# A change to a kernel

A Trainium2 kernel in Tile. Each change is traced through the code before it is run; then its result is given, and at the end why.

## The inputs

From the reference program:

~~~python
kernel_name = 'mk_gnn_preln_d1_gnn_r8_c1a144'
def setup_inputs(seed: int=0):
    np.random.seed(seed)
    _w = jnp.asarray
    def _rec_inputs():
        import jax
        import jax.numpy as jnp
        _gk = jax.random.key(seed)
        x = -0.0005121 + 1.001 * jax.random.normal(jax.random.fold_in(_gk, 1), (12500, 64), jnp.float32)
        _s = jax.random.randint(jax.random.fold_in(_gk, 2), (200000,), 0, 12500, jnp.int32)
        _d = jax.random.randint(jax.random.fold_in(_gk, 3), (200000,), 0, 12500, jnp.int32)
        _loop = jnp.arange(12500, dtype=jnp.int32)
        src = jnp.concatenate([_s, _d, _loop])
        dst = jnp.concatenate([_d, _s, _loop])
        _o = jnp.argsort(dst, stable=True)
        src = src[_o]
        dst = dst[_o]
        edge_attr_32 = -9.77346e-05 + 0.999888 * jax.random.normal(jax.random.fold_in(_gk, 12), (412500, 32), jnp.float32)
        return (x, src, dst, edge_attr_32)
    x, src, dst, edge_attr_32 = _rec_inputs()
    def _L0_gnn_setup():
        import jax, jax.numpy as jnp
        import numpy as np
        N_NODES = 6250
        N_EDGES = 200000
        NODE_DIM = 64
        EDGE_DIM = 32
        UNITS = 64
        def _glorot(key, shape):
            fan_in, fan_out = (shape[0], shape[1])
            lim = jnp.sqrt(6.0 / (fan_in + fan_out))
            return jax.random.uniform(key, shape, jnp.float32, -lim, lim)
        key = jax.random.key(seed)
        ks = jax.random.split(key, 16)
        msg_in = 2 * NODE_DIM + EDGE_DIM
        upd_in = NODE_DIM + UNITS
        return {'node_features': jax.random.normal(ks[0], (N_NODES, NODE_DIM), jnp.float32), 'edge_features': jax.random.normal(ks[1], (N_EDGES, EDGE_DIM), jnp.float32), 'senders': jax.random.randint(ks[2], (N_EDGES,), 0, N_NODES, jnp.int32), 'receivers': jnp.sort(jax.random.randint(ks[3], (N_EDGES,), 0, N_NODES, jnp.int32)), 'W1': _glorot(ks[4], (msg_in, UNITS)), 'b1': jnp.zeros((UNITS,), jnp.float32), 'W2': _glorot(ks[5], (UNITS, UNITS)), 'b2': jnp.zeros((UNITS,), jnp.float32), 'Wa1': _glorot(ks[6], (msg_in, UNITS)), 'ba1': jnp.zeros((UNITS,), jnp.float32), 'Wa2': _glorot(ks[7], (UNITS, 1)), 'ba2': jnp.zeros((1,), jnp.float32), 'Wu1': _glorot(ks[8], (upd_in, UNITS)), 'bu1': jnp.zeros((UNITS,), jnp.float32), 'Wu2': _glorot(ks[9], (UNITS, UNITS)), 'bu2': jnp.zeros((UNITS,), jnp.float32)}
    _L0_gnn_all = _L0_gnn_setup()
    _L0_gnn_in = {k: v for k, v in _L0_gnn_all.items() if k in ('W1', 'b1', 'W2', 'b2', 'Wa1', 'ba1', 'Wa2', 'ba2', 'Wu1', 'bu1', 'Wu2', 'bu2')}
    del _L0_gnn_all
    return {'x': x, 'src': src, 'dst': dst, 'edge_attr_32': edge_attr_32, 'L0_gnn_W1': _L0_gnn_in['W1'], 'L0_gnn_b1': _L0_gnn_in['b1'], 'L0_gnn_W2': _L0_gnn_in['W2'], 'L0_gnn_b2': _L0_gnn_in['b2'], 'L0_gnn_Wa1': _L0_gnn_in['Wa1'], 'L0_gnn_ba1': _L0_gnn_in['ba1'], 'L0_gnn_Wa2': _L0_gnn_in['Wa2'], 'L0_gnn_ba2': _L0_gnn_in['ba2'], 'L0_gnn_Wu1': _L0_gnn_in['Wu1'], 'L0_gnn_bu1': _L0_gnn_in['bu1'], 'L0_gnn_Wu2': _L0_gnn_in['Wu2'], 'L0_gnn_bu2': _L0_gnn_in['bu2']}
~~~

## The kernel

This version passes the check below. Parts that the changes do not touch are left out, as marked.

~~~python
from contextlib import ExitStack
import concourse.bass as bass
import concourse.tile as tile
from concourse import bass_isa, mybir
from concourse._compat import with_exitstack
from concourse.masks import make_identity
F32 = mybir.dt.float32
I32 = mybir.dt.int32
AF = mybir.ActivationFunctionType
ALU = mybir.AluOpType
AX = mybir.AxisListType
ENG = mybir.EngineType
PSUM = bass.MemoryType.PSUM
DRAM = bass.MemoryType.DRAM
P = 128
D = 64
DE = 32
U = 64
C = 2 * U
S1 = U + 1
K = 8
G = 16
R = 32
SHIFT = 8
W = R + SHIFT
WR = 64
H = K // 2
E2 = H * P
B = 4
NQ = 4
TABLES = 4
EPS = 1e-5
NEG = -3.0e38
BIG = 3.0e38
WHY = "a receiver's number; windows past the last node are padded"
@with_exitstack
def gnn_kernel(ctx: ExitStack, tc: tile.TileContext, n_edges, x, src, dst, dst_row, first, edge,
               W1, b1, W2, b2, Wa1, ba1, Wa2, ba2, Wu1, bu1, Wu2, bu2, out):
    nc = tc.nc
    NB = x.shape[0] // P
    T = src.shape[1]
    NG = T // K
    NP = NB * P
    CB = 14 if NB % 14 == 0 else 1
    full = n_edges // P
    const = ctx.enter_context(tc.tile_pool(name="const", bufs=1))
    dram = ctx.enter_context(tc.tile_pool(name="dram", bufs=1, space=DRAM))
    ts_d = dram.tile([NP, C], F32, name="ts_d")
    tr_d = dram.tile([NP + WR, C], F32, name="tr_d")
    hT_d = dram.tile([D, NB, P], F32, name="hT_d")
    bu_d = dram.tile([U, NB, P], F32, name="bu_d")
    xb_d = dram.tile([NP, D], F32, name="xb_d")
    ident = const.tile([P, P], F32, name="ident")
    make_identity(nc, ident)
    w_node = const.tile([D + 1, 2 * C + U], F32, name="w_node")
    nc.vector.memset(w_node[D:D + 1, C:2 * C], 0.0)
    nc.sync.dma_start(w_node[:D, 0:U], Wa1[0:D, :])
    nc.sync.dma_start(w_node[:D, U:C], W1[0:D, :])
    nc.sync.dma_start(w_node[D:D + 1, 0:U], ba1[None, :])
    nc.sync.dma_start(w_node[D:D + 1, U:C], b1[None, :])
    nc.scalar.dma_start(w_node[:D, C:C + U], Wa1[D:2 * D, :])
    nc.scalar.dma_start(w_node[:D, C + U:2 * C], W1[D:2 * D, :])
    nc.scalar.dma_start(w_node[:D, 2 * C:], Wu1[0:D, :])
    nc.scalar.dma_start(w_node[D:D + 1, 2 * C:], bu1[None, :])
    nc.vector.tensor_scalar(w_node[:, 0:2 * C], w_node[:, 0:2 * C], 0.5, None, op0=ALU.mult)
    we = const.tile([P, C], F32, name="we")
    nc.vector.memset(we, 0.0)
    for r in (0, 64, 96):
        nc.scalar.dma_start(we[r:r + DE, 0:U], Wa1[2 * D:, :])
        nc.scalar.dma_start(we[r:r + DE, U:], W1[2 * D:, :])
    nc.vector.tensor_scalar(we, we, 0.5, None, op0=ALU.mult)
    src_sb = const.tile([P, T], I32, name="src_sb")
    base_sb = const.tile([1, NG + 1], I32, name="base_sb")
    nc.scalar.dma_start(base_sb[:, :NG], first)
    def across(ap, n, name, dtype=F32, parts=P):
        t = const.tile([parts, n], dtype, name=name)
        nc.scalar.dma_start(t, bass.AP(tensor=ap.tensor, offset=ap.offset, ap=[[0, parts], [1, n]]))
        return t
    wa2 = across(Wa2, U, "wa2")
    ba2_c = across(ba2, 1, "ba2_c")
    bu2_r = across(bu2, D, "bu2_r")
    w2b = const.tile([S1, U], F32, name="w2b")
    nc.scalar.dma_start(w2b[:U, :], W2)
    nc.scalar.dma_start(w2b[U:S1, :], b2[None, :])
    wu1a = const.tile([U, U], F32, name="wu1a")
    nc.scalar.dma_start(wu1a, Wu1[D:, :])
    wu2 = const.tile([U, D], F32, name="wu2")
    nc.scalar.dma_start(wu2, Wu2)
    iota_w = const.tile([P, 2, W], F32, name="iota_w")
    nc.gpsimd.iota(iota_w, pattern=[[-SHIFT, 2], [1, W]], base=0, channel_multiplier=0,
                   allow_small_or_imprecise_dtypes=True)
    iota_p = const.tile([P, 1], F32, name="iota_p")
# ... lines 93 to 95 left out
    real = const.tile([P, K], F32, name="real")
# ... lines 97 to 99 left out
    unreal = const.tile([P, K], F32, name="unreal")
    nc.vector.tensor_scalar(unreal, real, 1.0, BIG, op0=ALU.subtract, op1=ALU.mult)
    zero = const.tile([P, P], F32, name="zero")
    nc.vector.memset(zero, 0.0)
    nc.scalar.dma_start(tr_d[NP:, :], zero[:WR, :])
    dloc = const.tile([P, T], F32, name="dloc")
    bj = const.tile([WR, NG, 2], F32, name="bj")
    far = const.tile([P, 3], F32, name="far")
    wrong = const.tile([P, 1], I32, name="wrong")
    gather = ctx.enter_context(tc.tile_pool(name="gather", bufs=8))
    with tc.tile_pool(name="node1", bufs=1) as node1, \
            tc.tile_pool(name="node", bufs=2) as node, \
            tc.tile_pool(name="node_ps", bufs=2, space=PSUM) as node_ps:
        x_v = x.rearrange("(p b) d -> p b d", b=NB)
        xcs = []
        for c in range(0, NB, CB):
            xc = node.tile([P, CB, D], F32, name="xc", bufs=3)
# ... lines 117 to 119 left out
        dst_sb = node1.tile([P, T], I32, name="dst_sb")
        nc.sync.dma_start(dst_sb, dst)
        base_p = node1.tile([P, NG], I32, name="base_p")
        nc.sync.dma_start(base_p, bass.AP(tensor=first.tensor, offset=first.offset,
                                          ap=[[0, P], [1, NG]]))
        hT = node1.tile([D + 1, NB, P], F32, name="hT")
        nc.gpsimd.memset(hT[D:D + 1], 1.0)
        def windows():
            nc.vector.tensor_tensor(dloc.rearrange("p (g k) -> p g k", k=K),
                                    dst_sb.rearrange("p (g k) -> p g k", k=K),
                                    base_p[:, :, None].to_broadcast([P, NG, K]), ALU.subtract)
            last4 = dloc.rearrange("p (g k) -> p g k", k=K)[:, :, H:]
            nc.vector.tensor_scalar(last4, last4, -float(SHIFT), None, op0=ALU.add)
            for h in range(2):
                nc.vector.tensor_scalar(bj[:, :, h], base_p[:WR, :], iota_p[:WR], float(SHIFT * h),
                                        op0=ALU.add, op1=ALU.add)
            fall = node1.tile([P, NG - 1], F32, name="fall")
            nc.vector.tensor_tensor(fall, base_p[:, :NG - 1], base_p[:, 1:], ALU.subtract)
            nc.vector.tensor_reduce(far[:, 2:3], fall, AX.X, ALU.max)
        for c in range(0, NB, CB):
# ... lines 140 to 142 left out
            mean = node.tile([P, CB], F32, name="mean")
            nc.vector.tensor_reduce(mean, xc, AX.X, ALU.add)
            nc.vector.tensor_scalar(mean, mean, 1.0 / D, None, op0=ALU.mult)
            xm = node.tile([P, CB, D], F32, name="xm")
            nc.vector.tensor_tensor(xm, xc, mean[:, :, None].to_broadcast([P, CB, D]), ALU.subtract)
            sq = node.tile([P, CB, D], F32, name="sq")
            nc.scalar.activation(sq, xm, AF.Square)
            rstd = node.tile([P, CB], F32, name="rstd")
# ... lines 151 to 154 left out
            h = node.tile([P, CB, D], F32, name="h")
            nc.vector.scalar_tensor_tensor(h, xm, 0.0, rstd[:, :, None].to_broadcast([P, CB, D]),
                                           op0=ALU.max, op1=ALU.mult)
            ts = node.tile([P, CB, C], F32, name="ts")
            for b in range(0, CB, 4):
                n = min(4, CB - b)
                pt = node_ps.tile([D, 4, P], F32, name="pt")
                for i in range(n):
                    nc.tensor.transpose(pt[:, i, :], h[:, b + i, :], ident)
                nc.vector.tensor_copy(hT[:D, c + b:c + b + n, :], pt[:, :n, :])
                pn = node_ps.tile([P, 4, C], F32, name="pn")
                for i in range(n):
                    nc.tensor.matmul(pn[:, i, :], hT[:, c + b + i, :], w_node[:, 0:C],
                                     start=True, stop=True)
                nc.scalar.copy(ts[:, b:b + n, :], pn[:, :n, :])
            nc.sync.dma_start(ts_d.rearrange("(p b) f -> p b f", b=NB)[:, c:c + CB, :], ts)
            nc.scalar.dma_start(hT_d[:, c:c + CB, :], hT[:D, c:c + CB, :])
        for c in range(0, NB, CB):
            tr = node.tile([P, CB, C], F32, name="tr")
            for b in range(0, CB, 4):
                n = min(4, CB - b)
                pn = node_ps.tile([P, 4, C], F32, name="pn")
                for i in range(n):
                    tc.keep_in_program_order(
                        nc.tensor.matmul(pn[:, i, :], hT[:, c + b + i, :], w_node[:, C:2 * C],
                                         start=True, stop=True))
                nc.vector.tensor_copy(tr[:, b:b + n, :], pn[:, :n, :])
            nc.scalar.dma_start(tr_d[:NP, :].rearrange("(p b) f -> p b f", b=NB)[:, c:c + CB, :], tr)
    one_pass(tc, n_edges, locals())
    again = nc.values_load(wrong[0:1, 0:1], min_val=0, max_val=1,
                           skip_runtime_bounds_check_because="it is the outcome of a comparison")
    with tc.If(again > 0):
        general(tc, n_edges, locals(), dst)
def node_bias(tc, b, v, work, ps):
    nc = tc.nc
    NB, w_node = v["NB"], v["w_node"]
    n = min(4, NB - b)
    hb = work.tile([D + 1, 4, P], F32, name="hb")
    nc.vector.memset(hb[D:, :, :], 1.0)
    nc.sync.dma_start(hb[:D, :n, :], v["hT_d"][:, b:b + n, :])
    pb = ps.tile([P, 4, P], F32, name="mt")
    nc.tensor.matmul(pb[:U, :n, :], w_node[:, 2 * C:], hb[:, :n, :], start=True, stop=True)
    bu = work.tile([U, 4, P], F32, name="bu")
    nc.scalar.copy(bu[:, :n, :], pb[:U, :n, :])
    nc.sync.dma_start(v["bu_d"][:, b:b + n, :], bu[:, :n, :])
def node_rest(tc, b, v, work):
    nc = tc.nc
    NB = v["NB"]
    n = min(4, NB - b)
    xt = work.tile([P, 4, P], F32, name="hb")[:, :n, :D]
    nc.sync.dma_start(xt, v["x"].rearrange("(p b) d -> p b d", b=NB)[:, b:b + n, :])
    nc.vector.tensor_tensor(xt, xt, v["bu2_r"][:, None, :].to_broadcast([P, n, D]), ALU.add)
    nc.sync.dma_start(v["xb_d"].rearrange("(p b) d -> p b d", b=NB)[:, b:b + n, :], xt)
def one_pass(tc, n_edges, v):
    nc = tc.nc
    NB, T, NG, NP, CB = (v[k] for k in ("NB", "T", "NG", "NP", "CB"))
    ident, iota_w, bj, dloc, src_sb, base_sb, real, unreal, far, wrong = (
        v[k] for k in ("ident", "iota_w", "bj", "dloc", "src_sb", "base_sb", "real", "unreal",
                       "far", "wrong"))
    ts_d, tr_d, bu_d, edge, dst_row = (v[k] for k in ("ts_d", "tr_d", "bu_d", "edge", "dst_row"))
    wa2, ba2_c, w2b, wu1a, wu2, we, gather = (
        v[k] for k in ("wa2", "ba2_c", "w2b", "wu1a", "wu2", "we", "gather"))
    ACTS, WINS, AHEAD = 8, 3, 2
    starts = list(range(0, NG - 1, B)) + [NG - 1]
    NS = len(starts)
    batch = [sum(1 for i in starts if i <= g) - 1 for g in range(NG)]
    size = [e - i for i, e in zip(starts, starts[1:] + [NG])]
    pin = tc.keep_in_program_order
    with ExitStack() as ctx:
        keep = ctx.enter_context(tc.tile_pool(name="keep", bufs=1))
        sums = keep.tile([P, NP + W], F32, name="sums")
        nmax = keep.tile([P, NS + 1], F32, name="nmax")
        nc.vector.memset(nmax[:, 0:1], BIG)
        scale = keep.tile([P, NS], F32, name="scale")
        total = keep.tile([P, 1], F32, name="total")
        nc.vector.memset(total, 0.0)
        start = keep.tile([P, 1], F32, name="start")
        nc.vector.memset(start[0:U], 0.0)
        nc.vector.memset(start[U:], BIG)
        wu2h = keep.tile([P, 2, D], F32, name="wu2h")
        nc.vector.memset(wu2h, 0.0)
        for h in range(2):
            nc.scalar.dma_start(wu2h[h * U:(h + 1) * U, h, :], wu2)
        nc.vector.tensor_scalar(wu2h, wu2h, 0.5, None, op0=ALU.mult)
        w2u = keep.tile([S1, U], F32, name="w2u")
        acts = [keep.tile([P, K, S1], F32, name=f"acts{i}") for i in range(ACTS)]
        for a in acts:
            nc.vector.memset(a[:, :, U:S1], 1.0)
        wins = [keep.tile([P, 2, 2, C], F32, name=f"wins{i}") for i in range(WINS)]
        for w in wins:
            nc.vector.memset(w, 0.0)
            for r in range(2):
                rows = slice(WR + r * DE, WR + (r + 1) * DE)
                nc.vector.tensor_copy(w[rows, :, r, :], we[rows, None, :].to_broadcast([DE, 2, C]))
        with tc.tile_pool(name="work2", bufs=2) as work2, \
                tc.tile_pool(name="small", bufs=3) as small, \
                tc.tile_pool(name="pre_ps", bufs=AHEAD + 1, space=PSUM) as pre_ps, \
                tc.tile_pool(name="one_ps", bufs=1, space=PSUM) as one_ps:
            pes, gss, lgs, ps_, psums, sps, pps, ohs, ees, mts = ({} for _ in range(10))
            w2t_ps = one_ps.tile([P, 4, P], F32, name="mt")[:U, 0, :S1]
            nc.tensor.transpose(w2t_ps, w2b, ident[:S1, :S1])
            w2t = small.tile([U, S1], F32, name="w2t", bufs=1)
            nc.vector.tensor_copy(w2t, w2t_ps)
            w2u_ps = one_ps.tile([P, 4, P], F32, name="mt")[:S1, 0, :U]
# ... lines 259 to 261 left out
            tr_w = bass.AP(tensor=tr_d.tensor, offset=tr_d.offset,
                           ap=[[C, NP + WR - SHIFT], [SHIFT * C, 2], [1, C]])
            def registers(g, engine, at):
                n = min(NQ, NG - g)
                _, regs = nc.values_load_multi_w_load_instructions(
                    base_sb[0:1, g:g + n], engines=[engine], min_val=0, max_val=NP - 1,
                    skip_runtime_bounds_check_because=WHY)
                for i in range(n):
                    at[g + i] = regs[i]
            def load(g):
# ... lines 272 to 274 left out
                gs = gss[g] = gather.tile([P, K, C], F32, name="gs")
# ... lines 276 to 279 left out
                if g % NQ == 0:
                    n = min(NQ, NG - g) * E2
                    eo = work2.tile([P, NQ, E2], F32, name="eo")
                    db = work2.tile([WR, NQ, E2], I32, name="db")
                    for i in range(g, min(g + NQ, NG)):
                        ees[i] = eo[:, i - g, :], db[:, i - g, :]
                    nc.sync.dma_start(eo.rearrange("p g e -> p (g e)")[WR:, :n],
                                      edge[:, g * E2:g * E2 + n])
                    for r in range(2):
                        nc.sync.dma_start(
                            db.rearrange("p g e -> p (g e)")[r * R:(r + 1) * R, :n],
                            bass.AP(tensor=dst_row.tensor, offset=dst_row[r:r + 1, g * E2:].offset,
                                    ap=[[0, R], [1, n]]))
                eo, db = ees.pop(g)
                win = wins[g % WINS]
                for r in range(2):
                    nc.sync.dma_start(win[r * R:(r + 1) * R, :, r, :],
                                      tr_w[bass.ds(at_sp[g], R), :, :])
                pin(nc.vector.tensor_tensor(
                    eo[:WR, :].rearrange("p (h e) -> p h e", h=2),
                    db.rearrange("p (h e) -> p h e", h=2),
                    bj[:, g, :, None].to_broadcast([WR, 2, E2 // 2]), ALU.is_equal))
                pe = pes[g] = pre_ps.tile([P, K, C], F32, name="pe")
                for q in range(H):
                    pin(nc.tensor.matmul(pe[:, 2 * q:2 * q + 2, :], eo[:, q * P:(q + 1) * P],
                                         win[:, q // 2, :, :], start=True, stop=True))
            def begin(g):
                pin(nc.vector.tensor_tensor(gss[g], pes[g], gss[g], ALU.add))
                pin(nc.scalar.activation(pes[g], gss[g], AF.Tanh))
            def end(g):
                s = batch[g]
                if g == starts[s]:
                    lgs[s] = small.tile([P, B * K], F32, name="lg")
                gs, th = gss.pop(g), pes.pop(g)
                pin(nc.vector.scalar_tensor_tensor(acts[g % ACTS][:, :, 0:U], th[:, :, U:C], 1.0,
                                                   gs[:, :, U:C], op0=ALU.add, op1=ALU.mult))
                att = work2.tile([P, K, U], F32, name="att")
                pin(nc.vector.scalar_tensor_tensor(att, th[:, :, 0:U], 1.0, gs[:, :, 0:U],
                                                   op0=ALU.add, op1=ALU.mult))
                pin(nc.vector.tensor_tensor(att, att, wa2[:, None, :].to_broadcast([P, K, U]),
                                            ALU.mult))
                k = (g - starts[s]) * K
                pin(nc.vector.tensor_reduce(lgs[s][:, k:k + K], att, AX.X, ALU.add))
                if g == starts[s] + size[s] - 1:
                    mts[s] = top(s)
            def top(s):
                n = size[s] * K
                lg = lgs[s]
                pin(nc.vector.tensor_tensor(lg[:, :n], lg[:, :n], ba2_c.to_broadcast([P, n]), ALU.add))
                if s == NS - 1:
                    pin(nc.vector.tensor_tensor(lg[:, n - K:n], lg[:, n - K:n], real, ALU.mult))
                    pin(nc.vector.tensor_tensor(lg[:, n - K:n], lg[:, n - K:n], unreal, ALU.add))
                mx = small.tile([P, 1], F32, name="mx")
                pin(nc.vector.tensor_reduce(mx, lg[:, :n], AX.X, ALU.max))
                mt = one_ps.tile([P, 4, P], F32, name="mt")[:, 0, :]
                pin(nc.tensor.transpose(mt, mx.to_broadcast([P, P]), ident))
                return mt
            def weigh(s):
                n = size[s] * K
                gm = small.tile([P, 1], F32, name="gm")
                pin(nc.vector.tensor_reduce(gm, mts.pop(s), AX.X, ALU.max, negate=True))
                pin(nc.vector.tensor_tensor(nmax[:, s + 1:s + 2], gm, nmax[:, s:s + 1], ALU.min))
                fall = small.tile([P, 1], F32, name="fall")
                pin(nc.vector.tensor_tensor(fall, nmax[:, s + 1:s + 2], nmax[:, s:s + 1], ALU.subtract))
                pin(nc.scalar.activation(scale[:, s:s + 1], fall, AF.Exp))
                p = ps_[s] = small.tile([P, B * K], F32, name="p")
                psum = small.tile([P, 1], F32, name="psum")
                pin(nc.scalar.activation(p[:, :n], lgs.pop(s)[:, :n], AF.Exp, bias=nmax[:, s + 1:s + 2],
                                         accum_out=psum))
                psums[s] = psum
            def same(g):
                oh = ohs[g] = work2.tile([P, K, W], F32, name="oh")
                pin(nc.vector.tensor_tensor(
                    oh.rearrange("p (h k) w -> p h k w", h=2),
                    dloc[:, g * K:(g + 1) * K].rearrange("p (h k) -> p h k", h=2)[:, :, :, None]
                    .to_broadcast([P, 2, H, W]),
                    iota_w[:, :, None, :].to_broadcast([P, 2, H, W]), ALU.is_equal))
            def by_node(g):
                k = (g - starts[batch[g]]) * K
                wt = work2.tile([P, K, W], F32, name="wt")
                pin(nc.vector.tensor_tensor(
                    wt, ohs.pop(g), ps_[batch[g]][:, k:k + K, None].to_broadcast([P, K, W]), ALU.mult))
                sp = sps[g] = one_ps.tile([S1, W], F32, name="sp")
                for j in range(K):
                    pin(nc.tensor.matmul(sp, acts[g % ACTS][:, j, :], wt[:, j, :],
                                         start=j == 0, stop=j == K - 1))
            def out_of(g):
                sp = sps[g]
                ss = sps[g] = work2.tile([S1, W], F32, name="ss")
                pin(nc.scalar.copy(ss, sp))
            def project(g):
                pp = pps[g] = one_ps.tile([P, 4, P], F32, name="mt")[:U, 0, :W]
                pin(nc.tensor.matmul(pp, w2u, sps.pop(g), start=True, stop=True))
            def put(g):
                if g % NQ == 0:
                    registers(g, ENG.DVE, at_dve)
# ... lines 376 to 378 left out
                if g == starts[s]:
                    pin(nc.vector.scalar_tensor_tensor(here, here, scale[:U, s:s + 1], pp,
                                                       op0=ALU.mult, op1=ALU.add))
                else:
                    pin(nc.vector.tensor_tensor(here, here, pp, ALU.add))
                pin(nc.vector.tensor_copy(sums[U:, bass.ds(at_dve[g], W)],
                                          nmax[U:, s + 1:s + 2].to_broadcast([P - U, W])))
            at, weighed = [None, None], [0]
            def weigh_upto(s):
                while weighed[0] <= s:
                    weigh(weighed[0])
                    weighed[0] += 1
            def sum_up(g):
                one, two = at
                if one is not None:
                    out_of(one)
                yield
                if two is not None:
                    put(two)
                yield
                if one is not None:
                    project(one)
                if g is not None:
                    s = batch[g]
                    weigh_upto(s)
                    same(g)
                    if g == starts[s]:
                        pin(nc.vector.scalar_tensor_tensor(total, total, scale[:, s:s + 1],
                                                           psums.pop(s), op0=ALU.mult, op1=ALU.add))
                    by_node(g)
                at[:] = g, one
                yield
            for g in range(AHEAD):
                load(g)
            done = 0
            for g in range(NG):
                more = None
                if done <= g - B - 1 and g < NG - 1 or g == NG - 2 and done < starts[batch[g]]:
                    more, done = sum_up(done), done + 1
                begin(g)
                if more:
                    next(more)
                if g < 4:
                    w = -(-(NP + W) // 4)
                    piece = sums[:, g * w:min((g + 1) * w, NP + W)]
                    pin(nc.scalar.activation(piece, start.to_broadcast([P, piece.shape[1]]), AF.Copy))
                if more:
                    next(more)
                if g + AHEAD < NG:
                    load(g + AHEAD)
                if more:
                    next(more)
                end(g)
                if batch[g] and g == starts[batch[g]]:
                    weigh_upto(batch[g] - 1)
                if g >= NG - 3:
                    upto = starts[batch[g]] - 1 if g == NG - 3 else g + 1
                    for i in list(range(done, upto)) + [None, None] * (g > NG - 3):
                        for _ in sum_up(i):
                            pass
                    done = max(done, upto)
                if g == min(30, NG):
                    pin(nc.vector.tensor_reduce(far[:, 0:1], dloc, AX.X, ALU.max))
                    pin(nc.vector.tensor_scalar(far[:, 0:1], far[:, 0:1], -float(R - 1), None,
                                                op0=ALU.add))
                if g == min(40, NG):
                    pin(nc.vector.tensor_reduce(far[:, 1:2], dloc, AX.X, ALU.min, negate=True))
                if g >= 16 and g // 4 - 4 < -(-NB // 4):
                    if g % 4 == 2:
                        node_bias(tc, (g // 4 - 4) * 4, v, work2, one_ps)
                    elif g % 4 == 0:
                        node_rest(tc, (g // 4 - 4) * 4, v, work2)
        with tc.tile_pool(name="upd1", bufs=1) as upd1, \
                tc.tile_pool(name="upd", bufs=3) as work, \
                tc.tile_pool(name="upd_ps", bufs=3, space=PSUM) as upd_ps:
            xb_v = v["xb_d"].rearrange("(p b) d -> p b d", b=NB)
            out_v = v["out"].rearrange("(p b) d -> p b d", b=NB)
            sv = sums[:, :NP].rearrange("f (p b) -> f b p", b=NB)
            last = nmax[:, NS:NS + 1]
            ones = upd1.tile([P, P], F32, name="ones")
            nc.vector.memset(ones, 1.0)
            all_ps = upd_ps.tile([P, P], F32, name="worst_ps", bufs=1)
            nc.tensor.matmul(all_ps[:, 0:1], ones, total, start=True, stop=True)
            inv = upd1.tile([P, 1], F32, name="inv")
            nc.vector.reciprocal(inv, all_ps[:, 0:1])
            assert NB % 2 == 0
            for c in range(0, NB, 2 * H):
                n = min(H, (NB - c) // 2)
                bu = work.tile([P, H, P], F32, name="bu_in")
                for h in range(2):
                    nc.sync.dma_start(bu[h * U:(h + 1) * U, :n, :], bu_d[:, c + h * n:c + (h + 1) * n, :])
                xb = work.tile([P, 2 * H, D], F32, name="xb")
                nc.sync.dma_start(xb[:, :2 * n, :], xb_v[:, c:c + 2 * n, :])
                fac = work.tile([U, 2 * H, P], F32, name="fac", bufs=2)
                nc.scalar.activation(fac[:, :2 * n, :], sv[U:, c:c + 2 * n, :], AF.Exp, bias=last[U:],
                                     scale=-1.0)
                uT = work.tile([P, H, P], F32, name="uT")
                for h in range(2):
                    cols = slice(h * n, (h + 1) * n)
                    nc.vector.scalar_tensor_tensor(
                        uT[h * U:(h + 1) * U, :n, :], sv[:U, c + h * n:c + (h + 1) * n, :], inv[:U],
                        fac[:, cols, :], op0=ALU.mult, op1=ALU.mult)
                nc.vector.tensor_tensor(uT[:, :n, :], uT[:, :n, :], bu[:, :n, :], ALU.add)
                th = work.tile([P, H, P], F32, name="th", bufs=2)
                nc.scalar.activation(th[:, :n, :], uT[:, :n, :], AF.Tanh, scale=0.5)
                nc.vector.scalar_tensor_tensor(uT[:, :n, :], th[:, :n, :], 1.0, uT[:, :n, :],
                                               op0=ALU.add, op1=ALU.mult)
                po = upd_ps.tile([P, H, 2, D], F32, name="po")
                for i in range(n):
                    nc.tensor.matmul(po[:, i, :, :], uT[:, i, :], wu2h, start=True, stop=True)
                res = work.tile([P, 2 * H, D], F32, name="res")
                nc.vector.tensor_tensor(res[:, :2 * n, :].rearrange("p (h i) d -> p i h d", h=2),
                                        po[:, :n, :, :],
                                        xb[:, :2 * n, :].rearrange("p (h i) d -> p i h d", h=2), ALU.add)
                nc.sync.dma_start(out_v[:, c:c + 2 * n, :], res[:, :2 * n, :])
            worst = upd1.tile([P, 1], F32, name="worst")
            nc.vector.tensor_reduce(worst, far, AX.X, ALU.max)
            worst_ps = upd_ps.tile([P, P], F32, name="worst_ps", bufs=1)
            nc.tensor.transpose(worst_ps, worst.to_broadcast([P, P]), ident)
            nc.vector.tensor_reduce(worst, worst_ps, AX.X, ALU.max)
            two = [work.tile([P, 2 * H, D], F32, name="res") for _ in range(3)]
            for t in two:
                nc.vector.tensor_scalar(t[:, 0, 0:1], worst, 0.0, None, op0=ALU.is_gt)
            nc.vector.tensor_tensor(two[0][:, 0, 0:1], two[0][:, 0, 0:1], two[1][:, 0, 0:1], ALU.max)
            nc.vector.tensor_tensor(wrong, two[0][:, 0, 0:1], two[2][:, 0, 0:1], ALU.max)
def general(tc, n_edges, v, dst):
    nc = tc.nc
    NB, T, NG, NP, CB, full = (v[k] for k in ("NB", "T", "NG", "NP", "CB", "full"))
    ident, src_sb, ts_d, tr_d, edge, dram = (
        v[k] for k in ("ident", "src_sb", "ts_d", "tr_d", "edge", "dram"))
    wa2, ba2_c, bu2_r, w2b, wu1a, wu2, bu_d, w_edge = (
        v[k] for k in ("wa2", "ba2_c", "bu2_r", "w2b", "wu1a", "wu2", "bu_d", "we"))
    with ExitStack() as ctx:
        keep = ctx.enter_context(tc.tile_pool(name="keep_g", bufs=1))
        act_d = dram.tile([P, T, S1], F32, name="act_d")
        sum_d = [dram.tile([NP + P, S1], F32, name=f"sum_d{r}") for r in range(TABLES)]
        before = keep.tile([P, P], F32, name="before")
        nc.vector.memset(before, 1.0)
        nc.gpsimd.affine_select(before, before, pattern=[[-1, P]], compare_op=ALU.is_gt, fill=0.0,
                                base=0, channel_multiplier=1)
        spare = keep.tile([P, 1], F32, name="spare")
        nc.gpsimd.iota(spare, pattern=[[0, 1]], base=NP, channel_multiplier=1,
                       allow_small_or_imprecise_dtypes=True)
        dst_sb = keep.tile([P, T], I32, name="dst_g")
        nc.sync.dma_start(dst_sb, dst)
        dstf = keep.tile([P, T], F32, name="dstf")
        nc.vector.tensor_copy(dstf, dst_sb)
        logit = keep.tile([P, T], F32, name="logit")
        zero = keep.tile([P, 9 * S1], F32, name="zero_g")
        nc.vector.memset(zero, 0.0)
        rows = (NP + P) // P
        for r in range(TABLES):
            flat = sum_d[r].rearrange("(p b) f -> p (b f)", p=P)
            for b in range(0, rows, 9):
                n = min(9, rows - b) * S1
                nc.scalar.dma_start(flat[:, b * S1:b * S1 + n], zero[:, :n])
        with tc.tile_pool(name="bu_g", bufs=2) as work, \
                tc.tile_pool(name="bu_g_ps", bufs=2, space=PSUM) as bu_ps:
            for b in range(0, NB, 4):
                node_bias(tc, b, v, work, bu_ps)
        with tc.tile_pool(name="gather_g", bufs=2) as gather, \
                tc.tile_pool(name="edge_g", bufs=2) as work, \
                tc.tile_pool(name="edge_g_ps", bufs=2, space=PSUM) as edge_ps:
            for g in range(0, T, G):
                ng = min(G, T - g)
                et = work.tile([DE, 2, G // 2 * P], F32, name="et")
# ... lines 545 to 547 left out
                act = work.tile([P, G, S1], F32, name="act")
                nc.vector.memset(act[:, :, U:S1], 1.0)
                for k in range(0, ng, K):
                    gs = gather.tile([P, K, C], F32, name="gs_g")
                    gd = gather.tile([P, K, C], F32, name="gd_g")
# ... lines 553 to 558 left out
                    pe = edge_ps.tile([P, K, C], F32, name="pe_g")
# ... lines 560 to 566 left out
                    att = work.tile([P, K, U], F32, name="att_g")
# ... lines 568 to 576 left out
        top = keep.tile([P, 1], F32, name="top")
        nc.vector.tensor_reduce(top, logit, AX.X, ALU.max)
        top_all = keep.tile([P, 1], F32, name="top_all")
        nc.gpsimd.partition_all_reduce(top_all, top, P, bass_isa.ReduceOp.max)
        nc.vector.tensor_scalar(top_all, top_all, -1.0, None, op0=ALU.mult)
        nc.scalar.activation(logit, logit, AF.Exp, bias=top_all)
        total = keep.tile([P, 1], F32, name="total_g")
        nc.vector.tensor_reduce(total, logit, AX.X, ALU.add)
        inv = keep.tile([P, 1], F32, name="inv_g")
        nc.gpsimd.partition_all_reduce(inv, total, P, bass_isa.ReduceOp.add)
        nc.vector.reciprocal(inv, inv)
        with tc.tile_pool(name="sums_g", bufs=2) as work, \
                tc.tile_pool(name="sums_g_ps", bufs=2, space=PSUM) as sums_ps:
            for g in range(0, T, G):
                ng = min(G, T - g)
                act = work.tile([P, G, S1], F32, name="act")
                nc.sync.dma_start(act[:, :ng, :], act_d[:, g:g + ng, :])
                for k in range(0, ng, K):
                    t = g + k
                    mine = dstf[:, t:t + K]
                    row = sums_ps.tile([P, K, P], F32, name="row")
                    for j in range(K):
                        nc.tensor.transpose(row[:, j, :], dstf[:, t + j:t + j + 1].to_broadcast([P, P]), ident)
                    same = work.tile([P, K, P], F32, name="same")
                    nc.vector.tensor_tensor(same, row, mine[:, :, None].to_broadcast([P, K, P]), ALU.is_equal)
                    weight = work.tile([P, K, P], F32, name="weight")
# ... lines 603 to 605 left out
                    later = work.tile([P, K], F32, name="later")
                    nc.vector.tensor_reduce(later, same, AX.X, ALU.max)
                    away = work.tile([P, K], F32, name="away")
                    nc.vector.tensor_scalar(away, mine, -1.0, spare, op0=ALU.mult, op1=ALU.add)
                    nc.vector.tensor_tensor(away, away, later, ALU.mult)
                    to = work.tile([P, K], I32, name="to")
                    nc.vector.tensor_tensor(to, away, mine, ALU.add)
                    ps = sums_ps.tile([P, K, P], F32, name="ps_g")
# ... lines 614 to 616 left out
                    sm = work.tile([P, K, S1], F32, name="sm")
# ... lines 618 to 626 left out
        with tc.tile_pool(name="upd_g", bufs=2) as work, \
                tc.tile_pool(name="upd_g_ps", bufs=2, space=PSUM) as upd_ps:
            for c in range(0, NB, CB):
                part = work.tile([P, TABLES, CB, S1], F32, name="part")
# ... lines 631 to 634 left out
                xc = work.tile([P, CB, D], F32, name="xc_g")
                nc.sync.dma_start(xc, x_v[:, c:c + CB, :])
                res = work.tile([P, CB, D], F32, name="res_g")
                for b in range(0, CB, 4):
                    n = min(4, CB - b)
                    pa = upd_ps.tile([S1, 4, P], F32, name="pa")
                    for i in range(n):
                        nc.tensor.transpose(pa[:, i, :], part[:, 0, b + i, :], ident)
                    sT = work.tile([S1, 4, P], F32, name="sT")
                    nc.vector.tensor_copy(sT[:, :n, :], pa[:, :n, :])
                    pg = upd_ps.tile([U, 4, P], F32, name="pg")
                    nc.tensor.matmul(pg[:, :n, :], w2b, sT[:, :n, :], start=True, stop=True)
                    aT = work.tile([U, 4, P], F32, name="aT")
                    nc.vector.tensor_scalar(aT[:, :n, :], pg[:, :n, :], inv[:U], None, op0=ALU.mult)
                    pu = upd_ps.tile([U, 4, P], F32, name="pu_g")
                    nc.tensor.matmul(pu[:, :n, :], wu1a, aT[:, :n, :], start=True, stop=True)
                    uT = work.tile([U, 4, P], F32, name="uT_g")
                    bb = work.tile([U, 4, P], F32, name="bb_g")
# ... lines 653 to 655 left out
                    po = upd_ps.tile([P, 4, D], F32, name="po_g")
# ... lines 657 to 662 left out
_WEIGHTS = ["W1", "b1", "W2", "b2", "Wa1", "ba1", "Wa2", "ba2", "Wu1", "bu1", "Wu2", "bu2"]
def kernel(x, src, dst, edge_attr_32, **weights):
# ... lines 665 to 667 left out
    x, src, dst, edge = (np.asarray(a) for a in (x, src, dst, edge_attr_32))
    n, e = x.shape[0], src.shape[0]
    nb = -(-n // P)
    t = -(-e // (P * K)) * K
    def padded(a, rows, mode="constant"):
        return np.pad(a, [(0, rows - a.shape[0])] + [(0, 0)] * (a.ndim - 1), mode=mode)
    dst_row = padded(dst, t * P, "edge")
# ... lines 675 to 687 left out
    args = [nc.dram_tensor(k, v.shape, mybir.dt.from_np(v.dtype), kind="ExternalInput").ap()
            for k, v in arrays.items()]
    out = nc.dram_tensor("out_0_dram", (nb * P, D), F32, kind="ExternalOutput").ap()
# ... lines 691 to 695 left out
~~~

## The check

Each version is built for the chip and then run in the instruction-level simulator with its race detector on. The run must end, and the outputs must be finite and agree with the reference within bounds. A version can fail by a data race, a semaphore race, a deadlock, NaN or inf, wrong values, a read of memory that it has not written, or a refusal by the build. The simulator fills memory that was never written with NaN and refuses most reads of bytes that still belong to an earlier tile. Tile gives a tile its slot at its first write; tiles of one tag take their slots in the order in which the code first writes them, while other ready work may be reordered; a deadlock over slots is found when the kernel is built.

## Change 1, to the kernel above

~~~diff
--- before.py
+++ after.py
@@ -49,6 +49,7 @@
     tr_d = dram.tile([NP + WR, C], F32, name="tr_d")
     hT_d = dram.tile([D, NB, P], F32, name="hT_d")
     bu_d = dram.tile([U, NB, P], F32, name="bu_d")
+    bq_d = dram.tile([U, NP], F32, name="bq_d")
     xb_d = dram.tile([NP, D], F32, name="xb_d")
     ident = const.tile([P, P], F32, name="ident")
     make_identity(nc, ident)
@@ -185,7 +186,7 @@
                            skip_runtime_bounds_check_because="it is the outcome of a comparison")
     with tc.If(again > 0):
         general(tc, n_edges, locals(), dst)
-def node_bias(tc, b, v, work, ps):
+def node_bias(tc, b, v, work, ps, quads=False):
     nc = tc.nc
     NB, w_node = v["NB"], v["w_node"]
     n = min(4, NB - b)
@@ -195,8 +196,12 @@
     pb = ps.tile([P, 4, P], F32, name="mt")
     nc.tensor.matmul(pb[:U, :n, :], w_node[:, 2 * C:], hb[:, :n, :], start=True, stop=True)
     bu = work.tile([U, 4, P], F32, name="bu")
-    nc.scalar.copy(bu[:, :n, :], pb[:U, :n, :])
-    nc.sync.dma_start(v["bu_d"][:, b:b + n, :], bu[:, :n, :])
+    if quads and n == 4:
+        nc.scalar.copy(bu.rearrange("u b p -> u (b p)").rearrange("u (p b) -> u b p", b=4), pb[:U])
+    else:
+        nc.scalar.copy(bu[:, :n, :], pb[:U, :n, :])
+    to = v["bq_d"].rearrange("u (b p) -> u b p", p=P) if quads else v["bu_d"]
+    nc.sync.dma_start(to[:, b:b + n, :], bu[:, :n, :])
 def node_rest(tc, b, v, work):
     nc = tc.nc
     NB = v["NB"]
@@ -211,11 +216,11 @@
     ident, iota_w, bj, dloc, src_sb, base_sb, real, unreal, far, wrong = (
         v[k] for k in ("ident", "iota_w", "bj", "dloc", "src_sb", "base_sb", "real", "unreal",
                        "far", "wrong"))
-    ts_d, tr_d, bu_d, edge, dst_row = (v[k] for k in ("ts_d", "tr_d", "bu_d", "edge", "dst_row"))
+    ts_d, tr_d, bq_d, edge, dst_row = (v[k] for k in ("ts_d", "tr_d", "bq_d", "edge", "dst_row"))
     wa2, ba2_c, w2b, wu1a, wu2, we, gather = (
         v[k] for k in ("wa2", "ba2_c", "w2b", "wu1a", "wu2", "we", "gather"))
     ACTS, WINS, AHEAD = 8, 3, 2
-    starts = list(range(0, NG - 1, B)) + [NG - 1]
+    starts = list(range(0, NG - 3, B)) + [NG - 3, NG - 2, NG - 1]
     NS = len(starts)
     batch = [sum(1 for i in starts if i <= g) - 1 for g in range(NG)]
     size = [e - i for i, e in zip(starts, starts[1:] + [NG])]
@@ -311,8 +316,11 @@
                 if g == starts[s]:
                     lgs[s] = small.tile([P, B * K], F32, name="lg")
                 gs, th = gss.pop(g), pes.pop(g)
-                pin(nc.vector.scalar_tensor_tensor(acts[g % ACTS][:, :, 0:U], th[:, :, U:C], 1.0,
-                                                   gs[:, :, U:C], op0=ALU.add, op1=ALU.mult))
+                def message():
+                    pin(nc.vector.scalar_tensor_tensor(acts[g % ACTS][:, :, 0:U], th[:, :, U:C], 1.0,
+                                                       gs[:, :, U:C], op0=ALU.add, op1=ALU.mult))
+                if g < NG - 1:
+                    message()
                 att = work2.tile([P, K, U], F32, name="att")
                 pin(nc.vector.scalar_tensor_tensor(att, th[:, :, 0:U], 1.0, gs[:, :, 0:U],
                                                    op0=ALU.add, op1=ALU.mult))
@@ -322,6 +330,8 @@
                 pin(nc.vector.tensor_reduce(lgs[s][:, k:k + K], att, AX.X, ALU.add))
                 if g == starts[s] + size[s] - 1:
                     mts[s] = top(s)
+                if g == NG - 1:
+                    message()
             def top(s):
                 n = size[s] * K
                 lg = lgs[s]
@@ -413,10 +423,12 @@
             done = 0
             for g in range(NG):
                 more = None
-                if done <= g - B - 1 and g < NG - 1 or g == NG - 2 and done < starts[batch[g]]:
+                if done <= g - B - 1 or g >= NG - 3 and done < g:
                     more, done = sum_up(done), done + 1
+                if more and g == NG - 1:
+                    next(more)
                 begin(g)
-                if more:
+                if more and g < NG - 1:
                     next(more)
                 if g < 4:
                     w = -(-(NP + W) // 4)
@@ -431,11 +443,13 @@
                 end(g)
                 if batch[g] and g == starts[batch[g]]:
                     weigh_upto(batch[g] - 1)
-                if g >= NG - 3:
-                    upto = starts[batch[g]] - 1 if g == NG - 3 else g + 1
-                    for i in list(range(done, upto)) + [None, None] * (g > NG - 3):
+                if g >= NG - 4:
+                    upto = g + (-3, -1, 0, 1)[g - NG + 4]
+                    for i in list(range(done, upto)) + [None, None] * (g == NG - 1):
                         for _ in sum_up(i):
                             pass
+                        if i == done and NG - 3 <= g < NG - 1:
+                            weigh_upto(batch[g])
                     done = max(done, upto)
                 if g == min(30, NG):
                     pin(nc.vector.tensor_reduce(far[:, 0:1], dloc, AX.X, ALU.max))
@@ -443,9 +457,17 @@
                                                 op0=ALU.add))
                 if g == min(40, NG):
                     pin(nc.vector.tensor_reduce(far[:, 1:2], dloc, AX.X, ALU.min, negate=True))
+                if g == min(44, NG):
+                    worst = small.tile([P, 1], F32, name="worst", bufs=1)
+                    pin(nc.vector.tensor_reduce(worst, far, AX.X, ALU.max))
+                    worst_ps = one_ps.tile([P, 4, P], F32, name="mt")[:, 0, :]
+                    pin(nc.tensor.transpose(worst_ps, worst.to_broadcast([P, P]), ident))
+                if g == min(45, NG):
+                    pin(nc.vector.tensor_reduce(worst, worst_ps, AX.X, ALU.max))
+                    pin(nc.vector.tensor_scalar(wrong, worst, 0.0, None, op0=ALU.is_gt))
                 if g >= 16 and g // 4 - 4 < -(-NB // 4):
                     if g % 4 == 2:
-                        node_bias(tc, (g // 4 - 4) * 4, v, work2, one_ps)
+                        node_bias(tc, (g // 4 - 4) * 4, v, work2, one_ps, quads=True)
                     elif g % 4 == 0:
                         node_rest(tc, (g // 4 - 4) * 4, v, work2)
         with tc.tile_pool(name="upd1", bufs=1) as upd1, \
@@ -453,54 +475,45 @@
                 tc.tile_pool(name="upd_ps", bufs=3, space=PSUM) as upd_ps:
             xb_v = v["xb_d"].rearrange("(p b) d -> p b d", b=NB)
             out_v = v["out"].rearrange("(p b) d -> p b d", b=NB)
-            sv = sums[:, :NP].rearrange("f (p b) -> f b p", b=NB)
+            sv = sums[:, :NP].rearrange("f (p b) -> f p b", b=NB)
             last = nmax[:, NS:NS + 1]
             ones = upd1.tile([P, P], F32, name="ones")
             nc.vector.memset(ones, 1.0)
-            all_ps = upd_ps.tile([P, P], F32, name="worst_ps", bufs=1)
+            all_ps = upd_ps.tile([P, P], F32, name="all_ps", bufs=1)
             nc.tensor.matmul(all_ps[:, 0:1], ones, total, start=True, stop=True)
             inv = upd1.tile([P, 1], F32, name="inv")
             nc.vector.reciprocal(inv, all_ps[:, 0:1])
-            assert NB % 2 == 0
+            assert NB % (2 * H) in (0, 2)
             for c in range(0, NB, 2 * H):
                 n = min(H, (NB - c) // 2)
-                bu = work.tile([P, H, P], F32, name="bu_in")
+                bu = work.tile([P, P * H], F32, name="bu_in")[:, :P * n]
                 for h in range(2):
-                    nc.sync.dma_start(bu[h * U:(h + 1) * U, :n, :], bu_d[:, c + h * n:c + (h + 1) * n, :])
+                    nc.sync.dma_start(bu[h * U:(h + 1) * U], bq_d[:, (c + h * n) * P:(c + (h + 1) * n) * P])
                 xb = work.tile([P, 2 * H, D], F32, name="xb")
                 nc.sync.dma_start(xb[:, :2 * n, :], xb_v[:, c:c + 2 * n, :])
-                fac = work.tile([U, 2 * H, P], F32, name="fac", bufs=2)
-                nc.scalar.activation(fac[:, :2 * n, :], sv[U:, c:c + 2 * n, :], AF.Exp, bias=last[U:],
-                                     scale=-1.0)
-                uT = work.tile([P, H, P], F32, name="uT")
+                fac = work.tile([U, P * 2 * H], F32, name="fac", bufs=2)[:, :P * 2 * n].rearrange(
+                    "u (p b) -> u p b", b=2 * n)
+                nc.scalar.activation(fac, sv[U:, :, c:c + 2 * n], AF.Exp, bias=last[U:], scale=-1.0)
+                uT = work.tile([P, P * H], F32, name="uT")[:, :P * n]
+                uv = uT.rearrange("u (p b) -> u p b", b=n)
                 for h in range(2):
-                    cols = slice(h * n, (h + 1) * n)
                     nc.vector.scalar_tensor_tensor(
-                        uT[h * U:(h + 1) * U, :n, :], sv[:U, c + h * n:c + (h + 1) * n, :], inv[:U],
-                        fac[:, cols, :], op0=ALU.mult, op1=ALU.mult)
-                nc.vector.tensor_tensor(uT[:, :n, :], uT[:, :n, :], bu[:, :n, :], ALU.add)
-                th = work.tile([P, H, P], F32, name="th", bufs=2)
-                nc.scalar.activation(th[:, :n, :], uT[:, :n, :], AF.Tanh, scale=0.5)
-                nc.vector.scalar_tensor_tensor(uT[:, :n, :], th[:, :n, :], 1.0, uT[:, :n, :],
-                                               op0=ALU.add, op1=ALU.mult)
+                        uv[h * U:(h + 1) * U], sv[:U, :, c + h * n:c + (h + 1) * n], inv[:U],
+                        fac[:, :, h * n:(h + 1) * n], op0=ALU.mult, op1=ALU.mult)
+                nc.vector.tensor_tensor(uT, uT, bu, ALU.add)
+                th = work.tile([P, P * H], F32, name="th", bufs=2)[:, :P * n]
+                nc.scalar.activation(th, uT, AF.Tanh, scale=0.5)
+                nc.vector.scalar_tensor_tensor(uT, th, 1.0, uT, op0=ALU.add, op1=ALU.mult)
                 po = upd_ps.tile([P, H, 2, D], F32, name="po")
                 for i in range(n):
-                    nc.tensor.matmul(po[:, i, :, :], uT[:, i, :], wu2h, start=True, stop=True)
+                    nc.tensor.matmul(po[:, i, :, :], uv[:, :, i], wu2h, start=True, stop=True)
                 res = work.tile([P, 2 * H, D], F32, name="res")
                 nc.vector.tensor_tensor(res[:, :2 * n, :].rearrange("p (h i) d -> p i h d", h=2),
                                         po[:, :n, :, :],
                                         xb[:, :2 * n, :].rearrange("p (h i) d -> p i h d", h=2), ALU.add)
                 nc.sync.dma_start(out_v[:, c:c + 2 * n, :], res[:, :2 * n, :])
-            worst = upd1.tile([P, 1], F32, name="worst")
-            nc.vector.tensor_reduce(worst, far, AX.X, ALU.max)
-            worst_ps = upd_ps.tile([P, P], F32, name="worst_ps", bufs=1)
-            nc.tensor.transpose(worst_ps, worst.to_broadcast([P, P]), ident)
-            nc.vector.tensor_reduce(worst, worst_ps, AX.X, ALU.max)
-            two = [work.tile([P, 2 * H, D], F32, name="res") for _ in range(3)]
-            for t in two:
-                nc.vector.tensor_scalar(t[:, 0, 0:1], worst, 0.0, None, op0=ALU.is_gt)
-            nc.vector.tensor_tensor(two[0][:, 0, 0:1], two[0][:, 0, 0:1], two[1][:, 0, 0:1], ALU.max)
-            nc.vector.tensor_tensor(wrong, two[0][:, 0, 0:1], two[2][:, 0, 0:1], ALU.max)
+            for _ in range(3):
+                nc.vector.memset(work.tile([P, 2 * H, D], F32, name="res")[:, 0, 0:1], 0.0)
 def general(tc, n_edges, v, dst):
     nc = tc.nc
     NB, T, NG, NP, CB, full = (v[k] for k in ("NB", "T", "NG", "NP", "CB", "full"))
~~~

### Trace

1. The hunks in order.
   - New DRAM tile `bq_d` [64, NP].
   - `node_bias(quads)`: another layout in `bu`, destination `bq_d`.
   - `one_pass` unpacks `bq_d` in place of `bu_d`.
   - `starts` ends in three batches of one group.
   - `end`: the write of `acts` moves behind `top` for the last group.
   - Loop: a new condition for `more`, an early `next(more)` at the last trip, and a tail that begins at NG-4 with new `upto` values and an extra `weigh_upto`.
   - `worst` moves to g = 44 and 45, in pool `small` and in PSUM tag `mt`.
   - The update phase uses a (p b) layout for `bu_in`, `fac`, `uT`, `th`, and the strided stationary `uv[:, :, i]`.
   - The `worst` block at the end becomes three memsets of tag `res`.

2. Constants. 412500 edges over 1024 gives 403 groups, so NG = 403. NB = 98, NP = 12544. `range(0, 400, 4)` ends at 396, so `starts` = 0, 4, ..., 396, 400, 401, 402 and NS = 103. Batch 98 is groups 392 to 395, batch 99 is 396 to 399, and batches 100, 101, 102 hold one group each. `size[99]` = 4, so `top(99)` is called in `end(399)`.

3. `bq_d`: do writer and reader agree? For b = 0, 4, ..., 92, n = 4 and `bu` holds column p*4+i, sent to columns b*128 to (b+4)*128. The reader at c (a multiple of 8), n = 4, takes (c+4h)*128 onward, the same quad, as p*4+i. At b = 96, n = 2 takes the else branch, block by block; the reader at c = 96 has n = 1 and takes one block per h. `98 % 8` = 2 satisfies the assertion. The 25 calls fall at g = 18, 22, ..., 114, so every column is written before the update phase. `general` still fills `bu_d` itself through its own `node_bias` call. Closed.

4. Update phase. `sv` is f p b over column p*98+b; `uv`, `fac` and `bu` all index (p, i). `po[:, i]` takes `uv[:, :, i]`, 128 columns at step n, from SBUF, which is legal for a stationary operand; the output is 128 fp32 columns in one bank. The three memsets write one element each of tag `res`. Values agree.

5. `worst` at g = 44 and 45. `far` columns 0 and 1 are written at g = 30 and 40, column 2 in `windows()`; the call of `windows()` is not printed. The transpose takes tag `mt`, one slot, behind `project(38)` of trip 44, whose reader `put(38)` comes at trip 45. Then `project(39)` at trip 45 needs the slot, freed by the reduce at the end of trip 45. Between them VectorE runs `same(40)`, the product in `by_node(40)` and `end(45)`. These need `wt`, `acts[5]` and `pes[45]`, whose PE producers or readers came in earlier trips. No cycle; TensorE only stalls. `wrong` gets 0 or 1 as int32 on all partitions.

6. The same `mt` question for a batch in mid-run. At g = 47, `project(41)` runs, then `end(47)` calls `top(11)`, whose transpose waits for `put(41)` at g = 48. At g = 48 `project(42)` waits for the slot that `top(11)` holds, released by the reduce in `weigh(11)`. That is reached by `weigh_upto(batch[g] - 1)` at the end of trip 48. `put(42)` comes at trip 49, after it. The order on VectorE is therefore `put(41)`, `weigh(11)`, `put(42)`: no cycle. The rule that emerges: after a `top`, only one `project` may be written before its `weigh`, and the `put` of that `project` must follow the `weigh`.

7. The tail at g = 399 (NG-4). From g = 5 on, each trip takes `sum_up(g-5)`, so at 399 it is `sum_up(394)`, which contains `project(393)`, and `done` becomes 395. `end(399)` calls `top(99)`: its transpose takes `mt` after `put(393)`. 399 is not a start, so `weigh_upto` is skipped. The new branch has `upto` = 399-3 = 396, so `sum_up(395)` runs: `out_of(394)`, `put(393)`, `project(394)`, `weigh_upto(98)`, `by_node(395)`. Batch 98 was weighed at g = 396, so nothing is weighed here. The added `weigh_upto(batch[g])` asks for `NG - 3 <= g`, which 399 fails. `project(394)` now waits for the `mt` slot of `top(99)`, freed only by `nc.vector.tensor_reduce(gm, mts.pop(s), ...)` of `weigh(99)`.

8. g = 400: `done` = 396 < 400, so `more = sum_up(396)` with `at` = (395, 394). `begin(400)`, then `out_of(395)`, then `put(394)`, then `load(402)`, and only in the third part `project(395)` and `weigh_upto(99)`. Is `weigh(99)` written anywhere before `put(394)`? The start-of-batch line at g = 400 is later still. So on VectorE the order is `put(394)`, then `weigh(99)`, and both are pinned by `keep_in_program_order`.

9. The cycle. `put(394)` reads `pp` (three of its lines are left out, but the printed accumulation reads `pp`, the tile of `project(394)`). `project(394)` waits for the single `mt` slot. The slot waits for the reduce in `weigh(99)`. That reduce is pinned behind `put(394)`. Could `project(394)` get the slot ahead of `top(99)`? Tiles of one tag are first written in code order, and `one_ps` has `bufs=1`, so it cannot.

10. Does the older tail share this? It had no `sum_up` after `end(399)`; at g = 400 `weigh_upto(99)` came right after `end(400)`, before the extra trips. The new tail is what moved a `project` and the next `put` between `top(99)` and `weigh(99)`.

11. Remaining trips. At g = 400, after `top(100)`, `sum_up(397)` writes `project(396)`, then the added `weigh_upto(100)` runs, then `sum_up(398)` has `put(396)`: in order. At g = 401, `sum_up(400)` writes `project(399)`, then `weigh(101)`, and `put(399)` follows at g = 402. At 402, `sum_up(402)` reaches `weigh(102)` after one `project(401)` at most. Only trip 399 lacks the weighing. The late `message()` of group 402 still precedes `by_node(402)`.

12. Weighing: the layouts and the moved `worst` close; the `mt` cycle between steps 7 and 8 does not depend on timing. Since slots are assigned when the kernel is built, the forecast is a deadlock over tag `mt` at build, before any value is computed.

Verdict before the run: it deadlocks (chance of passing: 5 in 100).

### Result

The version deadlocked.

~~~text
DeadlockException: Deadlock detected!
Tile mt_28602 (needed by I-28603, InstMatmult from kernel.py::382) is waiting for a slot of tag 'mt' (without tag= or offset=, a tile's tag is its name) of pool 'one_ps' (bufs=1); all of that tag's slots are held by mt_28596.
If the tiles on a line above must be live at the same time, raise bufs= for their tag or give some of them another tag.
  line 704, in kernel: with tile.TileContext(nc) as tc:
~~~

## Trying a fix

Steps 7 to 9 found this: `mt_28602` is likely the tile of `project(394)`, line 382 its matmul, and `mt_28596` that of `top(99)`. The guard `NG - 3 <= g` sets it off; `weigh(99)` must precede `put(394)`, so trip 399 needs the weighing that its neighbours have.

~~~diff
--- before.py
+++ after.py
@@ -449,5 +449,5 @@
                         for _ in sum_up(i):
                             pass
-                        if i == done and NG - 3 <= g < NG - 1:
+                        if i == done and g < NG - 1:
                             weigh_upto(batch[g])
                     done = max(done, upto)
~~~

After `sum_up(395)`, `weigh_upto(99)` reads and frees the slot of `top(99)`; `project(394)` takes it, and `put(394)` follows in trip 400. The transpose itself waits only for `put(393)`, which now precedes `weigh(99)`. The three slots of `p`, `psum` and `lg` suffice, since batch 96 is finished. Trips 400 to 402 keep the order of step 11. The remaining risk is a later fault in the new update layout, which no run has reached. Chance of passing: 88 in 100.

The patched version passed the check.

The build now completes and the check passes, as forecast; the patched version was not run on a chip. The patch cures the fault: only the place of `weigh(99)` changes, one trip earlier, and no hunk is given up. One phrase fails: "waits only for `put(393)`" omits `mx`, which the transpose reads. `put(393)` preceded `weigh(99)` before the patch too. The printed code shows no further place to mend.

## Why change 1 failed

A slot goes to tiles of one tag in code order, and a holder keeps it until its last reader. With one slot, no instruction that needs the next tile may be pinned ahead of that reader on the same engine. The rule is Tile's. Before the change, `weigh_upto(99)` ran after `end(400)`, ahead of the `sum_up(396)` that contains `put(394)`.

On a chip. The build stops while the instructions are being ordered, so no program exists and nothing reaches a chip.

The trace in hindsight. The forecast was right. Steps 7 to 9 decided it, and the patched version bears them out. Step 10 is partly false: in the older tail, `sum_up(395)` at g = 400 came after `end(399)` and already wrote `project(394)` between `top(99)` and `weigh(99)`. The new tail added `put(394)` there, and `project(395)` behind it.

Step 9 leaned on `put`, partly left out, though its printed lines do read `pp` under `pin`. Step 5 rested on the unprinted call of `windows()`, and its list of VectorE's work leaves out the update of `total` in `sum_up(40)`, whose other operands `weigh(10)` wrote in trip 44. In step 4, each memset writes one element in every partition, not one in all.

The failed run stopped at build and tested no values. The patched version keeps the `bq_d` layout, the early `worst` and the three memsets as they were, so its pass agrees with steps 3 to 5 in the simulator, though no run tested those hunks alone. Step 11's later trips also build there, with the same extra weighing at g = 400 and 401.

To carry over. When a loop's tail is reordered around a tag with one slot, list that tag's tiles in code order, and check that each holder's last reader, where it is pinned, is written before any instruction pinned on the same engine that needs the next tile, directly or through other instructions.
